# A change to a kernel

A Trainium2 kernel in raw Bass. Each change is traced through the code before it is run; then its result is given, and at the end why.

## The inputs

From the reference program:

~~~python
kernel_name = 'mk_seq_preln_d1_jaxref_r8_46ca5b'
_drawn_inputs = setup_inputs
def setup_inputs(seed: int=0):
    np.random.seed(seed)
    _w = jnp.asarray
    def _L0_attn_setup():
        import jax, jax.numpy as jnp
        import numpy as np
        D_MODEL = 128
        N_HEADS = 16
        D_HIDDEN = 512
        BATCH = 2
        N_CTX = 256
        def _split_heads(t, n_heads):
            B, S, D = t.shape
            return t.reshape(B, S, n_heads, D // n_heads).transpose(0, 2, 1, 3)
        key = jax.random.key(seed)
        ks = jax.random.split(key, 4)
        scale = 0.02
        x = jax.random.normal(ks[0], (BATCH, N_CTX, D_MODEL), dtype=jnp.float32)
        Wk = jax.random.normal(ks[1], (D_MODEL, D_MODEL), dtype=jnp.float32) * scale
        bk = jnp.zeros((D_MODEL,), dtype=jnp.float32)
        Wv = jax.random.normal(ks[2], (D_MODEL, D_HIDDEN), dtype=jnp.float32) * scale
        bv = jnp.zeros((D_HIDDEN,), dtype=jnp.float32)
        Wf = jax.random.normal(ks[3], (D_HIDDEN, D_MODEL), dtype=jnp.float32) * scale
        bf = jnp.zeros((D_MODEL,), dtype=jnp.float32)
        return {'x': x, 'Wk': Wk, 'bk': bk, 'Wv': Wv, 'bv': bv, 'Wf': Wf, 'bf': bf}
    _L0_attn_in = _L0_attn_setup()
    def _L0_ffn_setup():
        import jax, jax.numpy as jnp
        import numpy as np
        B, N, DIM = (2, 256, 128)
        HEADS, DIM_HEAD, EXPERTS = (8, 64, 8)
        SCALE = DIM_HEAD ** (-0.5)
        key = jax.random.key(seed)
        ks = jax.random.split(key, 6)
        dim_inner = HEADS * DIM_HEAD
        return {'x': jax.random.normal(ks[0], (B, N, DIM), jnp.float32), 'w_q': jax.random.normal(ks[1], (DIM, dim_inner), jnp.float32) * 0.02, 'w_k': jax.random.normal(ks[2], (DIM, dim_inner), jnp.float32) * 0.02, 'w_gate': jax.random.normal(ks[3], (DIM, HEADS * EXPERTS), jnp.float32) * 0.02, 'value_experts': jax.random.normal(ks[4], (EXPERTS, HEADS, DIM, DIM_HEAD), jnp.float32) * 0.02, 'output_experts': jax.random.normal(ks[5], (EXPERTS, HEADS, DIM_HEAD, DIM), jnp.float32) * 0.02}
    _L0_ffn_in = _L0_ffn_setup()
    _d = {'L0_attn_x': _L0_attn_in['x'], 'L0_attn_Wk': _L0_attn_in['Wk'], 'L0_attn_bk': _L0_attn_in['bk'], 'L0_attn_Wv': _L0_attn_in['Wv'], 'L0_attn_bv': _L0_attn_in['bv'], 'L0_attn_Wf': _L0_attn_in['Wf'], 'L0_attn_bf': _L0_attn_in['bf'], 'L0_ffn_w_q': _L0_ffn_in['w_q'], 'L0_ffn_w_k': _L0_ffn_in['w_k'], 'L0_ffn_w_gate': _L0_ffn_in['w_gate'], 'L0_ffn_value_experts': _L0_ffn_in['value_experts'], 'L0_ffn_output_experts': _L0_ffn_in['output_experts']}
    _x0 = _d['L0_attn_x']
    _d['L0_attn_x'] = jax.random.normal(jax.random.fold_in(jax.random.key(seed), 1), (8, 512, 128), dtype=_x0.dtype)
    del _x0
    return _d
def setup_inputs(seed=0):
    import zlib
    import numpy as np
    out = dict(_drawn_inputs(seed))
    spreads = {'L0_attn_bk': (0.0, 0.8), 'L0_attn_bv': (0.0, 0.738), 'L0_attn_bf': (0.0, 0.1)}
    factors = {'L0_attn_Wk': 8.0,
     'L0_attn_Wv': 8.0,
     'L0_attn_Wf': 5.086,
     'L0_ffn_w_q': 8.0,
     'L0_ffn_w_k': 8.0,
     'L0_ffn_w_gate': 8.0,
     'L0_ffn_value_experts': 8.0,
     'L0_ffn_output_experts': 8.0}
    for name, (base, spread) in spreads.items():
        noise = np.random.default_rng([zlib.crc32(name.encode()), seed]).standard_normal(out[name].shape)
        drawn = base * np.exp(spread * noise) if base else spread * noise
        out[name] = jnp.asarray(drawn.astype(out[name].dtype))
    for name, factor in factors.items():
        out[name] = (out[name] * factor).astype(out[name].dtype)
    return out
~~~

## The kernel

This version passes the check below. Parts that the changes do not touch are left out, as marked.

~~~python
import concourse.bass as bass
from concourse import mybir
from contextlib import ExitStack
F32 = mybir.dt.float32
F32R = mybir.dt.float32r
BF16 = mybir.dt.bfloat16
U32 = mybir.dt.uint32
ALU = mybir.AluOpType
ACT = mybir.ActivationFunctionType
AX = mybir.AxisListType
B, S, D = 8, 512, 128
P = 128
T = S // P
E = 8
HEADS = {"A": 16, "F": 8}
DV = {"A": 32, "F": 64}
GROUPS = 4
HG = {k: HEADS[k] // GROUPS for k in "AF"}
SPLIT_AT = 2
STAGES = 3
TILES = (((3, 0),), ((1, 0), (0, 256)), ((2, 0),))
EXP_LN = "natural_log_exp_and_others"
UNITS = {k: GROUPS * STAGES * HG[k] for k in "AF"}
NST = GROUPS * STAGES
DH = D // HEADS["A"]
SLICES = T
PARTS = 3
STACK = PARTS * PARTS * DH
KROWS = 96
NEG, POS = -3.0e38, 3.0e38
JUNK = 3
STEPS = {"A": 4, "F": 3}
EPS = 1e-5
SCALE = 0.125
RESTACK = {"A": 2 * PARTS + 1, "F": 2}
SENDS = 12
WRITES = 2 * PARTS
MROWS = {"A": PARTS, "F": 2}
BANK = {("F", "xT", 0): 0, ("F", "gate", 0): 1, ("F", "gmT", 0): 1, ("A", "xT", 0): 0, ("A", "K", 0): 1,
        ("F", "acc", 0): 1, ("F", "out", 0): 0, ("A", "W", 0): 1}
BANK.update({("F", "qk", u): u % 2 for u in range(8)})
BANK.update({("F", "moe1", u): u % 4 for u in range(T * E)})
BANK.update({(k, "T", g): 0 for k in "AF" for g in range(GROUPS)})
BANK.update({("A", "V", t): 2 + t % 2 for t in range(T)})
VALUES = [(2 * p + t, e) for p in range(T // 2) for e in range(E) for t in range(2)]
VALUES_AT = {p: range(*r) for p, r in enumerate(((0, 0), (0, 12), (12, 22), (22, T * E)))}
MAX_FROM, NEGATE_AT, TRANSPOSE_AT = 20, 27, 30
N_MAX = 2 * STAGES * HG["F"]
MAX_AT = {MAX_FROM + n: range(N_MAX * n // (T * E - MAX_FROM), N_MAX * (n + 1) // (T * E - MAX_FROM))
          for n in range(T * E - MAX_FROM)}
def choices(n):
    return sum(e > 0 for t, e in VALUES[:n])
def place(phases):
    at, u = {}, 0
    for phase, steps, first, units in phases:
        at.update({(phase, n): [] for n in range(steps)})
        for m in range(units):
            at[phase, first + m * (steps - first) // units].append(u)
            u += 1
    assert u == T * E
    return at
FIRST_AT = 12
FIRST = {FIRST_AT + n: (n,) for n in range(STAGES * HG["A"])}
OUTPUTS = place([("F", UNITS["F"], 14, 8), ("pre", STAGES * HG["A"], 0, 6), ("A", UNITS["A"], 0, 18)])
def build(nc, x, wk, bk, wv, bv, wf, bf, wq, wkf, wg, ve, oe, ident, consts, out):
    ctx = ExitStack()
    with ctx:
        def sb(name, shape, dt=F32):
            return ctx.enter_context(nc.sbuf_tensor(name, shape, dt))
        sems = []
        def sem(name):
            sems.append(ctx.enter_context(nc.semaphore(name)))
            return sems[-1]
        wk_h, wk_l = sb("wk_h", [P, D], F32R), sb("wk_l", [P, D], F32R)
        wv_h, wv_l = sb("wv_h", [P, S], F32R), sb("wv_l", [P, S], F32R)
        wq_h, wq_l = sb("wq_h", [P, S], F32R), sb("wq_l", [P, S], F32R)
        wkf_h, wkf_l = sb("wkf_h", [P, S], F32R), sb("wkf_l", [P, S], F32R)
        wg_h, wg_l = sb("wg_h", [P, 64], F32R), sb("wg_l", [P, 64], F32R)
        ve_h, ve_l = sb("ve_h", [P, E, S], F32R), sb("ve_l", [P, E, S], F32R)
        oe_sb = sb("oe_sb", [P, 4 * E, D])
        wf_sb = sb("wf_sb", [P, GROUPS, D])
        hots = sb("hots", [P, 2, E, S], BF16)
        ident_sb = sb("ident_sb", [P, P])
        ident_b = sb("ident_b", [P, P], BF16)
        mask = sb("mask", [P, S], BF16)
        bk_sb = sb("bk_sb", [P, 1])
        bv_sb = sb("bv_sb", [P, S])
        bf_sb = sb("bf_sb", [P, D])
        rank = sb("rank", [P, E])
        half = sb("half", [P, T])
        x_sb = sb("x_sb", [P, T, D])
        xn = {k: sb(f"xn{k}", [P, T, D]) for k in "AF"}
        x1 = sb("x1", [P, T, D])
        xh, xl = sb("xh", [P, S], F32R), sb("xl", [P, S], F32R)
        s1q, s1k = sb("s1q", [P, 8, S], F32R), sb("s1k", [P, 8, S], F32R)
        s2q, s2k = sb("s2q", [P, 8, S], F32R), sb("s2k", [P, 8, S], F32R)
# ... lines 97 to 101 left out
        at = sb("at", [P, 2, S])
# ... lines 103 to 124 left out
        def part(n):
            return pt[:, (2, 3, 6)[n // 2], :].bitcast(BF16)[:, (n % 2) * S:(n % 2) * S + S]
        def by_head(ap):
            return ap.rearrange("p (a e) -> p a e", e=E)
        def bank(name):
            return ctx.enter_context(nc.psum_tensor(name, [P, S], F32))
# ... lines 131 to 134 left out
        parts_d = {n: nc.dram_tensor(f"parts_{n}", (PARTS, DH, HEADS["A"], S), BF16).ap() for n in "qk"}
        zeros_d = nc.dram_tensor("zeros_d", (4, 4096), F32).ap()
        ones_d = nc.dram_tensor("ones_d", (2, 4096), F32).ap()
        onesb_d = nc.dram_tensor("onesb_d", (PARTS, 8192), BF16).ap()
        hot_d = nc.dram_tensor("hot_d", (64, S), BF16).ap()
# ... lines 140 to 143 left out
        cst = sem("cst")
        cleared = {n: sem(f"cleared_{n}") for n in ("sp", "pe", "act", "pool", "dve")}
        y_out = sem("y_out")
        first_of_batch = len(sems)
# ... lines 148 to 175 left out
        moe1_ready, based, chosen, vf = (sem(n) for n in ("moe1_ready", "based", "chosen", "vf"))
        hot_out, at_done, at_used = sem("hot_out"), sem("at_done"), sem("at_used")
        hots_in = [sem("hots_in0"), sem("hots_in1")]
        acc_copied, out_ready, y_done = (sem(n) for n in ("acc_copied", "out_ready", "y_done"))
        numbers = [s.num for s in sems[first_of_batch:]]
# ... lines 181 to 183 left out
        GS = 7
        def each_batch(name, eng, first, body, last):
            def meet():
                eng.drain().then_inc(arrived, 1)
                if name == "sp":
                    eng.wait_ge(arrived, 5)
                    eng.sem_clear(per_batch)
                    for go in cleared.values():
                        eng.sem_inc(go, 1)
                eng.wait_ge(cleared[name], 1)
                eng.sem_clear(cleared[name])
            first()
            meet()
            with eng.Fori(0, B - 1) as i:
                body(i)
                meet()
            last(B - 1)
        @block.sync
        def _(sp):
# ... lines 203 to 213 left out
            sp.dma_start(ks[STACK:STACK + PARTS], onesb_d.rearrange("p (h n) -> p h n", n=S)).then_inc(cst, 16)
            sp.dma_start(bf_sb[:], bf.partition_broadcast(P)).then_inc(w_in[1], 16)
            sp.dma_start(bv_sb[:], bv.partition_broadcast(P)).then_inc(w_in[1], 16)
            sp.dma_start(wf_sb[:], wf.rearrange("p (g d) -> p g d", d=D)).then_inc(w_in[1], 16)
            sp.sem_inc(y_out, 16)
            def parts_to_dram(name):
                first_part, ready = {"q": (0, (q1, q2, q3)), "k": (PARTS, (k1, k2, k3))}[name]
                for m in range(PARTS):
                    sp.wait_ge(ready[m], 1)
                    sp.dma_start(parts_d[name][m].rearrange("d h n -> h d n"), part(first_part + m)
                                 ).then_inc(parts_out, 16)
            def restack_a(g):
                n_rows, h = PARTS * DH, slice(g * HG["A"], (g + 1) * HG["A"])
                for m in range(PARTS):
                    r = slice(m * n_rows, (m + 1) * n_rows)
                    sp.dma_start(ks[r, h], parts_d["k"].rearrange("m d h n -> (m d) h n")[:, h]
                                 ).then_inc(restacked_a[g], 16)
                    sp.dma_start(qs[r, h], parts_d["q"][m:m + 1, :, h].to_broadcast([PARTS, DH, HG["A"], S])
                                 ).then_inc(restacked_a[g], 16)
                sp.dma_start(qs[STACK:STACK + PARTS, h],
                             zeros_d[0:3].bitcast(BF16).rearrange("p (h n) -> p h n", n=S)[:, h]
                             ).then_inc(restacked_a[g], 16)
            def restack_f():
                sp.dma_start(s2q[64:66].bitcast(F32), zeros_d[0:2].rearrange("p (h n) -> p h n", n=S)
                             ).then_inc(restacked, 16)
                sp.dma_start(s2k[64:66].bitcast(F32), ones_d.rearrange("p (h n) -> p h n", n=S)
                             ).then_inc(restacked, 16)
                for p in range(4):
                    if p == 2:
                        hots_to_dram()
                    sp.wait_ge(qk_lo, 2 * p + 2)
                    qh, ql, kh, kl = (pt[:, 4 * (p % 2) + n, :] for n in range(4))
                    for ab in range(2):
                        r, h = slice(64 * ab, 64 * ab + 64), 2 * p + ab
                        for dst, src in ((s1q[0:64, h], qh), (s1q[64:128, h], ql), (s1k[0:64, h], kh),
                                         (s1k[64:128, h], kh), (s2q[0:64, h], qh), (s2k[0:64, h], kl)):
                            sp.dma_start(dst.bitcast(F32), src[r]).then_inc(pair_sent[p % 2], 16)
            def maxima_rows(k, g):
                sp.wait_ge(t_done[k], g + 1)
                for m in range(MROWS[k]):
                    if k == "A":
                        dst, src = qs[STACK + m:STACK + m + 1, 4 * g:4 * g + 4], mt_a[16 * m:16 * m + 16, g % 2]
                    else:
                        dst = s2q[64 + m:65 + m, 2 * g:2 * g + 2].bitcast(F32)
                        src = mt_f[8 * m:8 * m + 8, g % 2]
                    sp.dma_start(dst.rearrange("o h (t n) -> o (h t) n", n=P), src).then_inc(mrow[k][g % 2], 16)
            def attention_a(beside):
                for g in range(GROUPS):
                    maxima_rows("A", g)
                    if beside and g == 1:
                        repeat_hots(3)
            def hots_to_dram():
                sp.wait_ge(gmt_done, 1)
                sp.dma_start(hot_d, gmt[:]).then_inc(hot_out, 16)
            def repeat_hots(p):
                if p == 0:
                    sp.wait_ge(hot_out, 16)
                elif p >= 2:
                    sp.wait_ge(at_done, (p - 1) * E)
                for a in range(2):
                    row = hot_d[(2 * p + a) * E:(2 * p + a + 1) * E].rearrange("e n -> (e n)")
                    sp.dma_start(hots[64 * a:64 * a + 64, p % 2].rearrange("p e n -> p (e n)"),
                                 row.partition_broadcast(64)).then_inc(hots_in[p % 2], 16)
            def store(i):
                sp.wait_ge(y_done, 1)
                dst = out[i] if isinstance(i, int) else out[bass.ds(i, 1)].rearrange("o s d -> (o s) d")
                sp.dma_start(dst.rearrange("(t p) d -> p t d", p=P), y_sb.rearrange("p (t d) -> p t d", d=D)).then_inc(y_out, 16)
            def store_landed():
                sp.wait_ge(y_out, 16)
                sp.sem_clear(y_out)
            def first():
                parts_to_dram("q")
                parts_to_dram("k")
                sp.wait_ge(parts_out, 16 * WRITES)
                for g in range(GROUPS):
                    restack_a(g)
                for dst, src in ((raw["wq"], wq), (raw["wkf"], wkf), (raw["wg"], wg),
                                 (ve_raw, ve.rearrange("p (e n) -> p e n", n=S))):
                    sp.dma_start(dst, src).then_inc(w_in[2], 16)
                attention_a(False)
                sp.wait_ge(split_hi, 6)
                sp.wait_ge(split_lo, 6)
                sp.dma_start(oe_sb[:], oe.rearrange("p (c d) -> p c d", d=D)).then_inc(oe_in, 16)
            def body(i):
                sp.dma_start(x_sb[:], x[bass.ds(i + 1, 1)].rearrange("o (t p) d -> p (o t) d", p=P)).then_inc(x_in, 16)
                restack_f()
                store_landed()
                maxima_rows("F", 0)
                maxima_rows("F", 1)
                parts_to_dram("q")
                repeat_hots(0)
                parts_to_dram("k")
                maxima_rows("F", 2)
                sp.wait_ge(parts_out, 16 * WRITES)
                for g in range(GROUPS):
                    if g == 2:
                        maxima_rows("F", 3)
                    sp.wait_ge(s_ready["F"], (g + 1) * STAGES * HG["F"])
                    restack_a(g)
                    if g == 0:
                        repeat_hots(1)
                repeat_hots(2)
                attention_a(True)
                store(i)
            def last(i):
                restack_f()
                store_landed()
                maxima_rows("F", 0)
                maxima_rows("F", 1)
                repeat_hots(0)
                repeat_hots(1)
                maxima_rows("F", 2)
                maxima_rows("F", 3)
                repeat_hots(2)
                repeat_hots(3)
                store(i)
                sp.wait_ge(y_out, 16)
            each_batch("sp", sp, first, body, last)
        @block.tensor
        def _(pe):
            mm = nc.tensor.matmul
            def mm3(dst, lh, ll, rh, rl):
                mm(dst, lh, rh, start=True, stop=False)
                mm(dst, ll, rh, start=False, stop=False)
                return mm(dst, lh, rl, start=False, stop=True)
            def free(banks, k, name, n, drained):
                b = BANK[(k, name, n)]
                if banks[b] is not None:
                    pe.wait_ge(*banks[b])
                banks[b] = drained
                return ps_m[b]
            def transposed(banks, k):
                dst = free(banks, k, "xT", 0, (xl_done[k], 1))
                for t in range(T):
                    pe.wait_ge(ln_xn[k], t + 1)
                    last = nc.tensor.transpose(dst[:, t * P:t * P + P], xn[k][:, t, :], ident_sb[:])
                last.then_inc(xt_ready[k], 1)
            def keys_a(banks):
                pe.wait_ge(xl_done["A"], 1)
                dst = free(banks, "A", "K", 0, (kf, 1))
                mm3(dst[:], wk_h[:], wk_l[:], xh[:], xl[:]).then_inc(k_ready, 1)
            def values_a(banks, beside):
                if beside:
                    pe.wait_ge(exp_done["F"], UNITS["F"])
                for t in range(T):
                    dst = free(banks, "A", "V", t, (va, t + 1))
                    r = slice(t * P, t * P + P)
                    mm3(dst[:], xh[:, r], xl[:, r], wv_h[:], wv_l[:]).then_inc(v_ready, 1)
# ... lines 362 to 378 left out
            def expert_values(banks, pair):
                for n in VALUES_AT[pair]:
# ... lines 381 to 384 left out
                    for u in MAX_AT.get(n, ()):
# ... lines 386 to 388 left out
                        if m == 0:
                            pe.wait_ge(pair_sent[g], 16 * SENDS)
                        max_unit("F", g, m, True)
                    if n == TRANSPOSE_AT:
                        maxima_transposed(banks, "F", 0)
            def gates_transposed(banks):
                dst = free(banks, "F", "gmT", 0, (gmt_done, 1))
                pe.wait_ge(gt_ready, 1)
                for t in range(T):
                    last = nc.tensor.transpose(dst[:].bitcast(BF16)[0:64, t * P:t * P + P], hot_b[:, t, :], ident_b[:])
                last.then_inc(gt_made, 1)
            def score(k, dst, h, rows, cols):
                (l1, l2), (r1, r2) = rows, cols
                if k == "A":
                    return mm(dst, l1[0:KROWS, h, l2], r1[0:KROWS, h, r2], start=True, stop=True)
                mm(dst, l1[0][:, h, l2], r1[0][:, h, r2], start=True, stop=False)
                return mm(dst, l1[1][0:KROWS, h, l2], r1[1][0:KROWS, h, r2], start=False, stop=True)
            Q = {"A": qs, "F": (s1q, s2q)}
            KK = {"A": ks, "F": (s1k, s2k)}
            def tile(n, m=1):
                return slice(n * P, (n + m) * P)
            def max_unit(k, g, n, beside):
                j, part_ = n // STAGES, n % STAGES
                h, u = g * HG[k] + j, g * STAGES * HG[k] + n
                if u >= 2:
                    pe.wait_ge(max_done[k], u - 1)
                elif k == "A" and beside:
                    pe.wait_ge(max_done["F"], UNITS["F"])
                dst = ps_max[u % 2]
                if part_ == 0:
                    last = score(k, dst[:], h, (Q[k], tile(3)), (KK[k], slice(0, S)))
                elif part_ == 1:
                    score(k, dst[:, 0:256], h, (Q[k], tile(1)), (KK[k], tile(0, 2)))
                    n0 = P if k == "A" else 2 * P
# ... lines 423 to 426 left out
            def maxima_transposed(banks, k, g):
                dst = free(banks, k, "T", g, (t_done[k], g + 1))
                pe.wait_ge(neg_ready[k], g + 1)
                if k == "A":
                    nc.tensor.transpose(dst[:].bitcast(BF16)[0:48, 0:P], nm_a[:, g % 2, :], ident_b[:]
                                        ).then_inc(t_ready[k], 1)
                else:
                    nc.tensor.transpose(dst[0:16, 0:P], nm_f[:, g % 2, :], ident_sb[:]).then_inc(t_ready[k], 1)
            def score_unit(k, g, s, j):
                u, h = (g * STAGES + s) * HG[k] + j, g * HG[k] + j
                if u >= 2:
                    pe.wait_ge(exp_done[k], u - 1)
                elif k == "A":
                    pe.wait_ge(va, T)
                else:
                    pe.wait_ge(chosen, choices(T * E))
                dst = ps_exp[u % 2]
                if s == 0:
                    last = score(k, dst[:], h, (KK[k], tile(0)), (Q[k], slice(0, S)))
                elif s == 1:
                    last = score(k, dst[:, 0:384], h, (KK[k], tile(1)), (Q[k], tile(1, 3)))
                else:
# ... lines 449 to 452 left out
            def weigh(k, n, beside):
                g, s, w = n // STAGES, n % STAGES, DV[k]
                pe.wait_ge(causal[k], n + 1)
                if s == 0:
                    if g >= 2:
                        pe.wait_ge(sums_out[k], g - 1)
                    elif k == "A" and beside:
                        pe.wait_ge(sums_out["F"], g + GROUPS - 1)
                blocks = {0: [(0, 0, 0, S)], 1: [(1, 1, 0, 384)], 2: [(2, 2, P, 384), (3, 3, 0, P)]}[s]
# ... lines 462 to 467 left out
            def product(u):
                pe.wait_ge(at_done, u + 1)
                mm(ps_m[1][:], oe_sb[:, u], at[:, u % 2], start=u == 0, stop=u == T * E - 1).then_inc(at_used, 1)
            def outputs(banks, phase, n):
                for u in OUTPUTS[phase, n]:
                    if u == 0:
                        free(banks, "F", "acc", 0, (acc_copied, 1))
                    if u >= 1:
                        product(u - 1)
            def outputs_end(banks):
                product(T * E - 1)
                dst = free(banks, "F", "out", 0, (y_done, 1))
                pe.wait_ge(acc_copied, 1)
                for t in range(T):
                    last = nc.tensor.transpose(dst[:, t * P:t * P + P], at[:, 0, t * P:t * P + P], ident_sb[:])
                last.then_inc(out_ready, 1)
            def maxima_ahead(step):
                if step == FIRST_AT:
                    pe.wait_ge(restacked_a[0], 16 * RESTACK["A"])
                for n in FIRST.get(step, ()):
                    max_unit("A", 0, n, True)
            def attention(banks, k, beside):
                n_units = STAGES * HG[k]
                for g in range(2):
                    if k == "F" or g == 0 and beside:
                        continue
                    pe.wait_ge(restacked_a[g], 16 * RESTACK["A"])
                    for n in range(n_units):
                        max_unit(k, g, n, beside)
                        if beside:
                            outputs(banks, "pre", n)
                        if g == 1 and n == n_units // 2 - 1:
                            maxima_transposed(banks, k, 0)
                if k == "F" and beside:
                    transposed(banks, "A")
                for g in range(GROUPS):
                    if k == "F" and g + 2 < GROUPS:
                        pe.wait_ge(pair_sent[g], 2 * 16 * SENDS)
                    elif g + 2 < GROUPS:
                        pe.wait_ge(restacked_a[g + 2], 16 * RESTACK["A"])
                    pe.wait_ge(mrow[k][g % 2], 16 * MROWS[k] * (g // 2 + 1))
                    for s in range(STAGES):
                        n = g * STAGES + s
                        for j in range(HG[k]):
                            score_unit(k, g, s, j)
                            if g + 2 < GROUPS:
                                max_unit(k, g + 2, s * HG[k] + j, beside)
                            if k == "F" or beside:
                                outputs(banks, k, n * HG[k] + j)
                            if k == "F" and beside:
                                maxima_ahead(n * HG[k] + j)
                            if s == 1 and j == 0 and g + 1 < GROUPS:
                                maxima_transposed(banks, k, g + 1)
                        if n > 0:
                            if n == 1 and k == "F":
                                pe.wait_ge(vf, T)
                            weigh(k, n - 1, beside)
                        if n == 0 and k == "F" and beside:
                            keys_a(banks)
                weigh(k, NST - 1, beside)
            def project_back(banks):
                dst = free(banks, "A", "W", 0, (x1_done, 1))
                for g in range(GROUPS):
                    for t in range(T):
                        if g == 0 and t == 0:
                            pe.wait_ge(gelu_done, 1)
                        elif g == GROUPS - 1:
                            pe.wait_ge(gelu_done, 2 + t)
                        last = mm(dst[:, t * P:t * P + P], osb[:, g, t * P:t * P + P], wf_sb[:, g],
                                  start=g == 0 and t == 0, stop=g == GROUPS - 1 and t == T - 1)
                last.then_inc(w_ready, 1)
            def first():
# ... lines 540 to 544 left out
                keys_a(banks)
                values_a(banks, False)
                pe.wait_ge(cst, 16 * 4)
                pe.wait_ge(set_v, 4)
                pe.wait_ge(set_p, 4)
                attention(banks, "A", False)
                pe.wait_ge(w_in[1], 16 * 3)
                project_back(banks)
# ... lines 553 to 557 left out
            def experts(banks, next_batch):
                project_f(banks)
                attention(banks, "F", next_batch)
            def body(i):
                banks = [None] * 4
                experts(banks, True)
                values_a(banks, True)
                attention(banks, "A", True)
                outputs_end(banks)
                project_back(banks)
            def last(i):
                banks = [None] * 4
                experts(banks, False)
                for phase, n in OUTPUTS:
                    if phase != "F":
                        outputs(banks, phase, n)
                outputs_end(banks)
            each_batch("pe", pe, first, body, last)
        @block.scalar
        def _(act):
            copy = lambda dst, src: nc.scalar.activation(dst, src, ACT.Copy)
            def x_high(k):
                act.wait_ge(xt_ready[k], 1)
                copy(xh[:], ps_m[BANK[(k, "xT", 0)]][:]).then_inc(xh_done[k], 1)
            def q_part0():
                act.wait_ge(xt_ready["A"], 1)
                copy(part(0), ps_m[BANK[("A", "xT", 0)]][:]).then_inc(q1, 1)
                x_high("A")
            def q_part1():
                act.wait_ge(q_r, 1)
                copy(part(1), rest).then_inc(q2, 1)
            def k_part0():
                act.wait_ge(k_ready, 1)
                act.wait_ge(q3, 1)
                nc.scalar.activation(rest, ps_m[BANK[("A", "K", 0)]][:], ACT.Identity,
                                     bias=bk_sb[:, 0:1]).then_inc(kf, 1)
                act.wait_ge(kf, 1)
                copy(part(3), rest).then_inc(k1, 1)
            def k_part1():
                act.wait_ge(k_r, 1)
                copy(part(4), rest).then_inc(k2, 1)
            def maxima(k, g):
                act.wait_ge(t_ready[k], g + 1)
                src = ps_m[BANK[(k, "T", g)]]
                if g >= 2:
                    act.wait_ge(mrow[k][g % 2], 16 * MROWS[k])
                if k == "A":
                    copy(mt_a[:, g % 2, :], src[:].bitcast(BF16)[0:48, 0:P]).then_inc(t_done[k], 1)
                else:
                    copy(mt_f[:, g % 2, :], src[0:16, 0:P]).then_inc(t_done[k], 1)
            def sums(k, g, beside):
                act.wait_ge(pv_done[k], (g + 1) * STAGES)
                if k == "A" and beside:
                    act.wait_ge(at_done, (g + 1) * E)
                copy(osb[:, g], ps_o[g % 2][:]).then_inc(sums_out[k], 1)
            def denominators(k, g, n):
                j, part_ = n // STAGES, n % STAGES
                u = g * STAGES * HG[k] + n
                act.wait_ge(max_done[k], u + 1)
                for t, c0 in TILES[part_]:
                    e, c = masked[:, u % JUNK, c0:c0 + (t + 1) * P], 4 * j + t
                    last = nc.scalar.activation(e, e, ACT.Exp, bias=low[:, g % 2, c:c + 1], scale=-1.0,
                                                accum_out=den[:, g % 2, c:c + 1])
                last.then_inc(den_done[k], 1)
            def logs(k, g, beside):
                c = 4 * HG[k]
                act.wait_ge(den_done[k], (g + 1) * STAGES * HG[k])
                if g >= 2:
                    act.wait_ge(neg_step[k], STEPS[k] * (g - 2) + 1)
                elif k == "A" and beside:
                    act.wait_ge(neg_step["F"], STEPS["F"] * (g + 2) + 1)
                nc.scalar.activation(lnd[:, g % 2, 0:c], den[:, g % 2, 0:c], ACT.Ln).then_inc(ln_done[k], 1)
            def attention(k, beside):
                n_units = STAGES * HG[k]
                for g in range(2):
                    if k == "F" or g == 1 or not beside:
                        for n in range(n_units):
                            denominators(k, g, n)
                            if g == 1 and n == (4 if k == "F" else n_units // 2 - 1):
                                maxima(k, 0)
                        logs(k, g, beside)
                if k == "F":
                    for sent in pair_sent:
                        act.wait_ge(sent, 2 * 16 * SENDS)
                    if beside:
                        q_part0()
                for g in range(GROUPS):
                    if g == SPLIT_AT and k == "A" and not beside:
                        expert_weights_high()
                    for s in range(STAGES):
                        n = g * STAGES + s
                        if n >= 2:
                            act.wait_ge(pv_done[k], n - 1)
                        for j in range(HG[k]):
                            u, m = n * HG[k] + j, s * HG[k] + j
                            act.wait_ge(s_ready[k], u + 1)
                            c0, c1 = ((0, S), (0, 384), (P, S))[s]
                            nc.scalar.activation(pt[:, (n % 2) * 4 + j, 0:c1 - c0], ps_exp[u % 2][:, c0:c1],
                                                 ACT.Exp).then_inc(exp_done[k], 1)
                            if m > 0 and g + 2 < GROUPS:
                                denominators(k, g + 2, m - 1)
                            elif m == 0 and 1 <= g and g + 1 < GROUPS:
                                denominators(k, g + 1, n_units - 1)
                                logs(k, g + 1, beside)
                            if k == "F" and beside:
                                for first in FIRST.get(u - 1, ()):
                                    denominators("A", 0, first)
                            if s == 1 and j == 0 and g + 1 < GROUPS:
                                maxima(k, g + 1)
                        if s == 0 and g > 0:
                            sums(k, g - 1, beside)
                        if k == "F" and beside:
                            if n == 0:
                                q_part1()
                            elif n == 1:
                                k_part0()
                            elif n == 2:
                                k_part1()
                if k == "F":
                    sums(k, GROUPS - 1, beside)
                    if beside:
                        for first in FIRST[NST * HG[k] - 1]:
                            denominators("A", 0, first)
                        logs("A", 0, True)
            def gelu():
                g = GROUPS - 1
# ... lines 684 to 689 left out
            def experts(next_batch):
                x_high("F")
                act.wait_ge(gate_ready, 1)
                nc.scalar.activation(g_s, ps_m[BANK[("F", "gate", 0)]][:, 0:256], ACT.Exp, scale=-1.0
                                     ).then_inc(gate_exp, 1)
                for u in range(8):
                    act.wait_ge(qk_ready, u + 1)
                    if u % 2 == 0 and u >= 4:
                        act.wait_ge(pair_sent[u // 2 % 2], 16 * SENDS)
                    nc.scalar.activation(pt[:, 4 * (u // 2 % 2) + 2 * (u % 2)].bitcast(F32R),
                                         ps_m[BANK[("F", "qk", u)]][:], ACT.Copy,
                                         scale=(SCALE, 1.0)[u % 2]).then_inc(qk_hi, 1)
                    if u % 2 == 1:
                        for n in VALUES_AT[u // 2]:
                            t, e = VALUES[n]
                            if e == 0:
                                act.wait_ge(moe1_ready, n + 1)
                                copy(val[:, t], ps_m[BANK[("F", "moe1", n)]][:]).then_inc(based, 1)
                    if u == 3:
                        act.wait_ge(gt_made, 1)
                        copy(gmt[:], ps_m[BANK[("F", "gmT", 0)]][:].bitcast(BF16)[0:64, 0:S]).then_inc(gmt_done, 1)
                        act.wait_ge(zabs_made, 1)
                        nc.scalar.activation(zabs[:], zabs[:], ACT.Exp, scale=-1.0).then_inc(soft_made, 1)
                        act.wait_ge(soft_made, 1)
                        nc.scalar.activation(zabs[:], zabs[:], ACT.Ln, bias=1.0).then_inc(soft_made, 1)
                attention("F", next_batch)
            def outputs_end():
                act.wait_ge(at_used, T * E)
                copy(at[:, 0], ps_m[BANK[("F", "acc", 0)]][:]).then_inc(acc_copied, 1)
            def expert_weights_high():
                act.wait_ge(w_in[2], 16 * 4)
                for dst, name in ((wq_h, "wq"), (wkf_h, "wkf"), (wg_h, "wg")):
                    copy(dst[:], raw[name]).then_inc(split_hi, 1)
                copy(ve_h[:], ve_raw).then_inc(split_hi, 1)
            def first():
                nc.scalar.preload_act_table_set(EXP_LN)
                act.wait_ge(w_in[0], 16 * 4)
                copy(wk_h[:], gflat[:, 0:128]).then_inc(split_hi, 1)
                copy(wv_h[:], gflat[:, 128:640]).then_inc(split_hi, 1)
                q_part0()
                q_part1()
                k_part0()
                k_part1()
                act.wait_ge(split_lo, 2)
                attention("A", False)
                gelu()
            def body(i):
                nc.scalar.preload_act_table_set(EXP_LN)
                experts(True)
                attention("A", True)
                outputs_end()
                gelu()
            def last(i):
                nc.scalar.preload_act_table_set(EXP_LN)
                experts(False)
                outputs_end()
            each_batch("act", act, first, body, last)
        @block.gpsimd
        def _(pool):
            tt = nc.gpsimd.tensor_tensor
            nc.gpsimd.memset(half[:], -0.5).then_inc(set_p, 1)
            def inverse_deviation(k):
                pool.wait_ge(ln_ve[k], 1)
                tt(rstd[:], veps[:], half[:], ALU.pow).then_inc(ln_rs[k], 1)
            def residual():
                pool.wait_ge(ln_xn["A"], T)
                tt(x_sb[:], x_sb[:], xn["A"][:], ALU.add).then_inc(resid, 1)
                pool.wait_ge(resid, 1)
                tt(x_sb[:], x_sb[:], bf_sb[:].unsqueeze(1).to_broadcast([P, T, D]), ALU.add).then_inc(resid, 1)
            def attention(k):
                for n in range(NST):
                    pool.wait_ge(exp_done[k], (n + 1) * HG[k])
                    s0, m = (n % 2) * 4, 2 if n % STAGES == 2 else 1
                    v = pt[:, s0:s0 + HG[k], 0:m * P].rearrange("p h (m c) -> p h m c", c=P)
                    nc.gpsimd.affine_select(out=v, in_=v, compare_op=ALU.is_ge, fill=0.0, base=0,
                                            pattern=[[0, HG[k]], [0, m], [1, P]], channel_multiplier=-1
                                            ).then_inc(causal[k], 1)
            def gated_values():
                for t in range(T):
                    pool.wait_ge(chosen, choices((t // 2 + 1) * 2 * E))
                    v = val[:, t].rearrange("p (h k) -> p h k", k=64)
                    tt(v, v, gmax[:, t * 8:t * 8 + 8].unsqueeze(2).to_broadcast([P, 8, 64]), ALU.mult
                       ).then_inc(vf, 1)
            def first():
                pool.wait_ge(set_p, 1)
                inverse_deviation("A")
                nc.gpsimd.memset(s2q[:].bitcast(F32), 0.0).then_inc(set_p, 1)
                nc.gpsimd.memset(s2k[:].bitcast(F32), 0.0).then_inc(set_p, 1)
                pool.wait_ge(set_v, 2)
                nc.gpsimd.affine_select(out=mask[:, S - P:S], in_=mask[:, S - P:S], compare_op=ALU.is_ge, fill=NEG,
                                        base=0, pattern=[[-1, P]], channel_multiplier=1).then_inc(set_p, 1)
                pool.wait_ge(w_in[1], 16 * 3)
                residual()
                attention("A")
            def experts(next_batch):
                inverse_deviation("F")
                if next_batch:
                    inverse_deviation("A")
                gated_values()
            def body(i):
                experts(True)
                attention("F")
                residual()
                attention("A")
            def last(i):
                experts(False)
                attention("F")
            each_batch("pool", pool, first, body, last)
        @block.vector
        def _(dve):
            v = nc.vector
            def statistics(k, src):
                for t in range(T):
                    v.bn_stats(st[:, t, :], src[:, t, :]).then_inc(ln_st[k], 1)
                for t in range(T):
                    dve.wait_ge(ln_st[k], t + 1)
                    v.bn_aggr(mv[:, t, :], st[:, t, :]).then_inc(ln_mv[k], 1)
                dve.wait_ge(ln_mv[k], T)
                v.tensor_scalar(veps[:], mv[:, :, 1], EPS, None, ALU.add).then_inc(ln_ve[k], 1)
            def normalise(k, src):
                dve.wait_ge(ln_rs[k], 1)
                for t in range(T):
                    v.tensor_scalar(xn[k][:, t, :], src[:, t, :], mv[:, t, 0:1], rstd[:, t:t + 1],
                                    ALU.subtract, ALU.mult).then_inc(ln_xn[k], 1)
            def x_low(k):
                dve.wait_ge(xh_done[k], 1)
                v.tensor_tensor(xl[:], ps_m[BANK[(k, "xT", 0)]][:], xh[:].bitcast(F32), ALU.subtract
                                ).then_inc(xl_done[k], 1)
            def q_rest():
                dve.wait_ge(q1, 1)
                dve.wait_ge(xh_done["A"], 1)
                v.tensor_tensor(rest, ps_m[BANK[("A", "xT", 0)]][:], part(0), ALU.subtract).then_inc(q_r, 1)
                x_low("A")
            def q_part2():
                dve.wait_ge(q2, 1)
                v.tensor_tensor(part(2), rest, part(1), ALU.subtract).then_inc(q3, 1)
            def k_rest():
                dve.wait_ge(k1, 1)
                v.tensor_tensor(rest, rest, part(3), ALU.subtract).then_inc(k_r, 1)
            def k_part2():
                dve.wait_ge(k2, 1)
                v.tensor_tensor(part(5), rest, part(4), ALU.subtract).then_inc(k3, 1)
            def values_a():
                for t in range(T):
                    dve.wait_ge(v_ready, t + 1)
                    v.tensor_tensor(val[:, t], ps_m[BANK[("A", "V", t)]][:], bv_sb[:], ALU.add).then_inc(va, 1)
            def max_unit(k, g, n, beside):
                j, part_ = n // STAGES, n % STAGES
                u = g * STAGES * HG[k] + n
                if u >= JUNK:
                    dve.wait_ge(den_done[k], u - JUNK + 1)
                elif k == "A" and beside:
                    dve.wait_ge(den_done["F"], UNITS["F"])
                dve.wait_ge(max_ready[k], u + 1)
# ... lines 844 to 876 left out
            def outputs(phase, n):
                for u in OUTPUTS[phase, n]:
                    if u >= 2:
                        dve.wait_ge(at_used, u - 1)
                    if u % E == 0:
                        p = u // E
                        dve.wait_ge(hots_in[p % 2], 2 * 16 * (p // 2 + 1))
                        dve.wait_ge(sums_out["F"], u // E + 1)
                    v.tensor_tensor(at[:, u % 2], osb[:, u // E], hots[:, u // E % 2, u % E], ALU.mult
                                    ).then_inc(at_done, 1)
            def outputs_end():
                dve.wait_ge(out_ready, 1)
                v.tensor_tensor(y_sb, ps_m[BANK[("F", "out", 0)]][:],
                                x1[:].rearrange("p t d -> p (t d)"), ALU.add).then_inc(y_done, 1)
            def attention(k, beside):
                n_units = STAGES * HG[k]
                for g in range(2):
                    if k == "F" or g == 0 and beside:
                        continue
                    for n in range(n_units):
                        max_unit(k, g, n, beside)
                        if beside:
                            outputs("pre", n)
                        elif g == 1 and n == 2:
                            negate(k, 0)
                if k == "F" and beside:
                    q_rest()
                for g in range(GROUPS):
                    if g == SPLIT_AT and k == "A" and not beside:
                        expert_weights_low()
                    for s in range(STAGES):
                        n = g * STAGES + s
                        for j in range(HG[k]):
                            u, m = n * HG[k] + j, s * HG[k] + j
                            if g + 2 < GROUPS:
                                max_unit(k, g + 2, m, beside)
                            if k == "F" or beside:
                                outputs(k, u)
                            if k == "F" and beside:
                                for first in FIRST.get(u, ()):
                                    max_unit("A", 0, first, True)
                            if m == 1 and g + 1 < GROUPS:
                                negate(k, g + 1)
                        if k == "F" and beside:
                            if n == 0:
                                q_part2()
                            elif n == 1:
                                k_rest()
                            elif n == 2:
                                k_part2()
            def gate_ops():
                def step(n, ins):
                    ins.then_inc(gate_step, 1)
                def after(n):
                    dve.wait_ge(gate_step, n)
                dve.wait_ge(gate_exp, 1)
                dve.wait_ge(gate_ready, 1)
                v.tensor_reduce(zmax[:], by_head(ps_m[BANK[("F", "gate", 0)]][:, 0:256]), AX.X, ALU.max
                                ).then_inc(gate_exp, 1)
# ... lines 936 to 961 left out
            def log_gates():
                dve.wait_ge(gate_exp, 2)
                v.tensor_scalar(zlow[:], zmax[:], 0.0, None, ALU.min).then_inc(low_gate, 1)
                dve.wait_ge(low_gate, 1)
                v.scalar_tensor_tensor(out=zabs[:], in0=zlow[:], scalar=-2.0, in1=zmax[:], op0=ALU.mult,
                                       op1=ALU.add).then_inc(zabs_made, 1)
            def log_gates_end():
                dve.wait_ge(soft_made, 2)
                v.tensor_tensor(lng[:].rearrange("p (h t) -> p h t", t=T),
                                zlow[:].rearrange("p (t h) -> p h t", t=T),
                                zabs[:].rearrange("p (t h) -> p h t", t=T), ALU.subtract).then_inc(lng_made, 1)
            def experts(next_batch):
                statistics("F", x1)
                normalise("F", x1)
                x_low("F")
                if next_batch:
                    dve.wait_ge(x_in, 16)
                    statistics("A", x_sb)
                    normalise("A", x_sb)
                gates = gate_ops()
                for u in range(8):
                    dve.wait_ge(qk_hi, u + 1)
                    hi = pt[:, 4 * (u // 2 % 2) + 2 * (u % 2)]
                    lo = pt[:, 4 * (u // 2 % 2) + 2 * (u % 2) + 1]
                    v.scalar_tensor_tensor(out=lo.bitcast(F32R), in0=ps_m[BANK[("F", "qk", u)]][:],
                                           scalar=(SCALE, 1.0)[u % 2], in1=hi, op0=ALU.mult, op1=ALU.subtract
                                           ).then_inc(qk_lo, 1)
                    if u < 4:
                        next(gates)
                        next(gates)
                    if u == 0:
                        log_gates()
                    elif u == 5:
                        log_gates_end()
                    if u % 2 == 1:
                        expert_values(u // 2)
            def expert_values(pair):
                for n in VALUES_AT[pair]:
# ... lines 1000 to 1007 left out
                    for u in MAX_AT.get(n, ()):
                        g, m = divmod(u, STAGES * HG["F"])
                        max_unit("F", g, m, True)
                    if n == NEGATE_AT:
                        negate("F", 0)
            def first_layer(beside):
                if beside:
                    dve.wait_ge(y_done, 1)
                dve.wait_ge(w_ready, 1)
                dve.wait_ge(resid, 2)
                v.tensor_tensor(x1[:].rearrange("p t d -> p (t d)"), ps_m[BANK[("A", "W", 0)]][:],
                                x_sb[:].rearrange("p t d -> p (t d)"), ALU.add).then_inc(x1_done, 1)
            def low_half(n, hi, lo, raw):
                dve.wait_ge(split_hi, n + 1)
                v.tensor_tensor(lo[:], raw, hi[:].bitcast(F32), ALU.subtract).then_inc(split_lo, 1)
            def expert_weights_low():
                dve.wait_ge(w_in[2], 16 * 4)
                for n, (hi, lo, name) in enumerate(((wq_h, wq_l, "wq"), (wkf_h, wkf_l, "wkf"), (wg_h, wg_l, "wg"))):
                    low_half(2 + n, hi, lo, raw[name])
                low_half(5, ve_h, ve_l, ve_raw)
            def first():
# ... lines 1029 to 1045 left out
                values_a()
                attention("A", False)
                first_layer(False)
            def body(i):
                experts(True)
                attention("F", True)
                values_a()
                negate("A", 0)
                attention("A", True)
                outputs_end()
                first_layer(True)
            def last(i):
                experts(False)
                attention("F", False)
                for phase, n in OUTPUTS:
                    if phase != "F":
                        outputs(phase, n)
                outputs_end()
            each_batch("dve", dve, first, body, last)
_NAMES = ["x", "wk", "bk", "wv", "bv", "wf", "bf", "wq", "wkf", "wg", "ve", "oe", "ident", "consts"]
def kernel(L0_attn_x, L0_attn_Wk, L0_attn_bk, L0_attn_Wv, L0_attn_bv, L0_attn_Wf, L0_attn_bf,
# ... lines 1067 to 1076 left out
    values = [L0_attn_x, L0_attn_Wk, L0_attn_bk, L0_attn_Wv, L0_attn_bv, wf, L0_attn_bf, L0_ffn_w_q,
              L0_ffn_w_k, L0_ffn_w_gate, ve, oe, np.eye(P, dtype=np.float32), consts]
    nc = bacc.Bacc("TRN2", target_bir_lowering=False, num_devices=1)
    arrays, args = {}, []
    for name, a in zip(_NAMES, values):
        a = np.ascontiguousarray(a)
        arrays[f"in_{name}"] = a
        args.append(nc.dram_tensor(f"in_{name}", a.shape, mybir.dt.from_np(a.dtype), kind="ExternalInput").ap())
    out = nc.dram_tensor("out_0", (B, S, D), F32, kind="ExternalOutput").ap()
# ... lines 1086 to 1089 left out
~~~

## The check

Each version is built for the chip and then run in the instruction-level simulator with its race detector on. The run must end, and the outputs must be finite and agree with the reference within bounds. A version can fail by a data race, a semaphore race, a deadlock, NaN or inf, wrong values, a read of memory that it has not written, or a refusal by the build. The simulator fills memory that was never written with NaN and refuses most reads of bytes that still belong to an earlier tile.

## Change 1, to the kernel above

~~~diff
--- before.py
+++ after.py
@@ -62,6 +62,7 @@
 FIRST_AT = 12
 FIRST = {FIRST_AT + n: (n,) for n in range(STAGES * HG["A"])}
 OUTPUTS = place([("F", UNITS["F"], 14, 8), ("pre", STAGES * HG["A"], 0, 6), ("A", UNITS["A"], 0, 18)])
+HOTS_AT = {("F", 1): 0, ("F", 4): 1, ("A", 0): 2, ("A", 4): 3}
 def build(nc, x, wk, bk, wv, bv, wf, bf, wq, wkf, wg, ve, oe, ident, consts, out):
     ctx = ExitStack()
     with ctx:
@@ -260,20 +261,9 @@
             def attention_a(beside):
                 for g in range(GROUPS):
                     maxima_rows("A", g)
-                    if beside and g == 1:
-                        repeat_hots(3)
             def hots_to_dram():
                 sp.wait_ge(gmt_done, 1)
                 sp.dma_start(hot_d, gmt[:]).then_inc(hot_out, 16)
-            def repeat_hots(p):
-                if p == 0:
-                    sp.wait_ge(hot_out, 16)
-                elif p >= 2:
-                    sp.wait_ge(at_done, (p - 1) * E)
-                for a in range(2):
-                    row = hot_d[(2 * p + a) * E:(2 * p + a + 1) * E].rearrange("e n -> (e n)")
-                    sp.dma_start(hots[64 * a:64 * a + 64, p % 2].rearrange("p e n -> p (e n)"),
-                                 row.partition_broadcast(64)).then_inc(hots_in[p % 2], 16)
             def store(i):
                 sp.wait_ge(y_done, 1)
                 dst = out[i] if isinstance(i, int) else out[bass.ds(i, 1)].rearrange("o s d -> (o s) d")
@@ -301,7 +291,6 @@
                 maxima_rows("F", 0)
                 maxima_rows("F", 1)
                 parts_to_dram("q")
-                repeat_hots(0)
                 parts_to_dram("k")
                 maxima_rows("F", 2)
                 sp.wait_ge(parts_out, 16 * WRITES)
@@ -310,9 +299,6 @@
                         maxima_rows("F", 3)
                     sp.wait_ge(s_ready["F"], (g + 1) * STAGES * HG["F"])
                     restack_a(g)
-                    if g == 0:
-                        repeat_hots(1)
-                repeat_hots(2)
                 attention_a(True)
                 store(i)
             def last(i):
@@ -320,12 +306,8 @@
                 store_landed()
                 maxima_rows("F", 0)
                 maxima_rows("F", 1)
-                repeat_hots(0)
-                repeat_hots(1)
                 maxima_rows("F", 2)
                 maxima_rows("F", 3)
-                repeat_hots(2)
-                repeat_hots(3)
                 store(i)
                 sp.wait_ge(y_out, 16)
             each_batch("sp", sp, first, body, last)
@@ -756,14 +738,25 @@
                 tt(x_sb[:], x_sb[:], xn["A"][:], ALU.add).then_inc(resid, 1)
                 pool.wait_ge(resid, 1)
                 tt(x_sb[:], x_sb[:], bf_sb[:].unsqueeze(1).to_broadcast([P, T, D]), ALU.add).then_inc(resid, 1)
-            def attention(k):
+            def attention(k, beside=True):
                 for n in range(NST):
+                    if beside and (k, n) in HOTS_AT:
+                        repeat_hots(HOTS_AT[k, n])
                     pool.wait_ge(exp_done[k], (n + 1) * HG[k])
                     s0, m = (n % 2) * 4, 2 if n % STAGES == 2 else 1
                     v = pt[:, s0:s0 + HG[k], 0:m * P].rearrange("p h (m c) -> p h m c", c=P)
                     nc.gpsimd.affine_select(out=v, in_=v, compare_op=ALU.is_ge, fill=0.0, base=0,
                                             pattern=[[0, HG[k]], [0, m], [1, P]], channel_multiplier=-1
                                             ).then_inc(causal[k], 1)
+            def repeat_hots(p):
+                if p == 0:
+                    pool.wait_ge(hot_out, 16)
+                elif p >= 2:
+                    pool.wait_ge(at_done, (p - 1) * E)
+                for a in range(2):
+                    row = hot_d[(2 * p + a) * E:(2 * p + a + 1) * E].rearrange("e n -> (e n)")
+                    pool.dma_start(hots[64 * a:64 * a + 64, p % 2].rearrange("p e n -> p (e n)"),
+                                 row.partition_broadcast(64)).then_inc(hots_in[p % 2], 16)
             def gated_values():
                 for t in range(T):
                     pool.wait_ge(chosen, choices((t // 2 + 1) * 2 * E))
@@ -780,7 +773,7 @@
                                         base=0, pattern=[[-1, P]], channel_multiplier=1).then_inc(set_p, 1)
                 pool.wait_ge(w_in[1], 16 * 3)
                 residual()
-                attention("A")
+                attention("A", False)
             def experts(next_batch):
                 inverse_deviation("F")
                 if next_batch:
@@ -794,6 +787,8 @@
             def last(i):
                 experts(False)
                 attention("F")
+                repeat_hots(2)
+                repeat_hots(3)
             each_batch("pool", pool, first, body, last)
         @block.vector
         def _(dve):
~~~

### Trace

1. The hunks, in order.
 - `HOTS_AT` is added: keys (phase, n), values p = 0..3.
 - sp `attention_a`: `repeat_hots(3)` at g == 1 is removed, and the sp definition of `repeat_hots` goes too.
 - sp `body`: `repeat_hots(0)`, `(1)` and `(2)` are removed.
 - sp `last`: all four calls are removed.
 - Pool `attention` gains `beside=True` and calls `repeat_hots` before its `exp_done` wait. A Pool `repeat_hots` is defined. It touches `hot_d`, `hots` slot p % 2, `hot_out`, `at_done` and `hots_in[p % 2]`.
 - Pool `first`: `attention("A", False)`.
 - Pool `last`: `repeat_hots(2)` and `(3)` after `attention("F")`.

2. Names and operands. `HEADS`-style module constants are visible inside `build`, so `HOTS_AT` resolves. The Pool `repeat_hots` is a local of the Pool function and is bound before `each_batch` calls anything. No sp call of `repeat_hots` remains. The DMA is DRAM to SBUF, with `hot_d` BF16 and `hots` BF16, so no cast is involved. Each one fills 64 partitions with 8 × 512 × 2 = 8192 contiguous bytes. The destination steps partitions in dim 0 only, and the repeated rows are on the source side, which may broadcast. By the Trainium skill's DMA page, plain DMAs may be issued from GpSimd. Nothing is allocated, and the scratch for descriptors is a fixed carveout.

3. How often does each p run? In `body`, Pool runs `attention("F")` with beside True: n = 1 gives p = 0 and n = 4 gives p = 1. Then `attention("A")`: n = 0 gives p = 2 and n = 4 gives p = 3. In `last`, F gives 0 and 1, and the explicit calls give 2 and 3. In `first`, beside is False, so no copy is issued before any `hot_d` exists. Every batch with an F phase therefore gets two DMAs per p, and `hots_in[0]` and `hots_in[1]` each end at 4 × 16 = 64.

4. The consumer's schedule. F has 24 steps, and `14 + m * 10 // 8` puts u = 0..7 at steps 14, 15, 16, 17, 19, 20, 21, 22. "pre" has 12 steps and u = 8..13 at 0, 2, 4, 6, 8, 10. "A" has 48 steps and u = 14.. at `m * 48 // 18` = 0, 2, 5, 8, ...; u = 24 (m = 10) falls at step 26. DVE waits `hots_in` at u = 0 (slot 0, 32), u = 8 (slot 1, 32), u = 16 (slot 0, 64) and u = 24 (slot 1, 64).

5. Can p = 0 block Pool for ever? Pool stands at `pool.wait_ge(hot_out, 16)` before F n = 1. `hot_out` comes from `hots_to_dram` in `restack_f` at p == 2, behind `gmt_done`. ACT gives that in `experts` at u == 3 after `gt_made`, which PE gives from `gt_ready`. None of the printed lines needs `causal["F"]`, which Pool withholds here. Some lines of the gate work are left out, but it stands before the F attention on all engines. The old order had the same copy before u = 0; the new one issues it by n = 1, and DVE first needs it at step 14, which is n = 7.

6. Can p = 2 block Pool? It waits `at_done` ≥ 8 before A n = 0. The eighth increment is u = 7 at F step 22. That step needs slot 0 at 32 (issued at F n = 1), `sums_out["F"]` ≥ 1, and `at_used` ≥ 6. PE makes `product(5)` when it reaches u = 6 at step 21. ACT's first F sum needs `pv_done` 3, behind causal 3, already issued. Pool has by then issued all twelve F selects, so it holds nothing these steps require. `residual()` before it waits for `ln_xn["A"]`, produced in DVE's `experts`, and for `resid` 1, its own first add.

7. Can p = 3 form a cycle in A? Pool waits `at_done` ≥ 16 before select n = 4. The sixteenth increment is u = 15, at DVE step 2 of A, in n = 0. The wait there is `at_used` ≥ 14: `product(13)` is issued when PE handles u = 14 at step 0. ACT at n = 0 does not wait on `pv_done`. Thus DVE gets through step 2 with no causal value above those Pool has issued. What of the "pre" entries? u = 8 needs slot 1 at 32, issued at F n = 4 without a further wait, and `sums_out["F"]` ≥ 2. Then u = 16 at step 5 needs p = 2, issued at A n = 0, and u = 24 at step 26 needs p = 3, issued before n = 4's select. Of `at_done`, ACT's `sums("A", 1)` needs 16, and the one for g = 2 needs 24, reached at step 24. The chain is acyclic.

8. `last`. After F, DVE runs u = 8..15 on slot 1, then u = 16 wants slot 0 at 64. Pool's p = 2 needs `at_done` 8, already reached; p = 3 needs 16, reached by u = 15 before u = 16 waits. Both are satisfied.

9. Overwriting a slot. Does p = 2 write slot 0 while DVE reads u ≤ 7? `(p - 1) * E` = 8, and each `at_done` increment is attached to the `tensor_tensor` that reads the slot, so all eight reads are complete. For p = 3 the count 16 covers u = 8..15 of slot 1. For p = 0 and p = 1 the earlier readers belong to the preceding batch, and `meet` (drain, `arrived` 5, `cleared`) lies between.

10. Could a `hots_in` wait be met by the wrong increments? The skill's DMA page warns that two DMAs in flight on one semaphore mix counts. For 32 both DMAs of p = 0 must be complete, since those of p = 2 are issued only after `at_done` 8, itself behind the 32 wait. The same holds for slot 1 with 16. The 64 wait requires all four. Their unordered completion on the Pool queue does not matter.

11. `hot_d` and the clear. Pool waits `hot_out` 16 before p = 0, and p = 1..3 are issued later by Pool, so the DRAM rows have landed. The next batch's `hots_to_dram` follows `meet`; DVE had waited for 64 on both slots, so the reads of `hot_d` were over. SP clears `per_batch` after all five arrive; Pool's wait for `hot_out` and DVE's waits for `hots_in` precede their arrivals, so no increment is outstanding.

12. The waits SP lost: `hot_out` 16, `at_done` 8 and `at_done` 16. Did later SP DMAs lean on them? `maxima_rows("A", 0)` waits `t_done["A"]` 1, which descends from `negate("A", 0)`, issued by DVE after the whole F attention and thus after eight `at_done`. `maxima_rows("A", 2)` needs `t_done` 3, behind `negate("A", 2)` at DVE step 13, later than u = 15. `hot_out` protected the read of `gmt`; its next printed write is in the following batch, behind `meet`. The placement of `gmt` is in left-out lines, so an alias cannot be checked, but Pool now takes that wait before F select 1, so later `weigh` steps inherit it.

13. Pool's neighbours. The DMA writes `hots`, while the selects work on `pt`; no bytes are shared. VectorE in a 2-port mode can hold back descriptor writing, which the skill describes as a stall until the instruction ends, not a lock between waits. It costs time only.

14. Weighing. No certain fault was met. The riskiest new access is the p = 3 copy into slot 1 amid the A selects, and `pool.wait_ge(at_done, (p - 1) * E)`, with u = 15 placed at A step 2, closes both its overwrite and its deadlock. What remains is the unseen aliasing of `gmt` and some builder detail. The forecast is a pass.

Verdict before the run: it passes the check (chance of passing: 89 in 100).

### Result

The version failed with a semaphore race.

~~~text
SemaphoreRace: Pool (I-3191) drains, which waits for semaphore $208 hots_in0 to reach 128, the software DGE's count for the DMAs it queued on it, but the semaphore is at 64 after being decremented or cleared without a dma_reset: on hardware Pool is still waiting (dma_reset the semaphore before clearing it).
~~~

## Trying a fix

The message belongs to Pool's `eng.drain()` in `meet`. The change made `repeat_hots` use `pool.dma_start`, so the software DGE counts the increments on `hots_in`. Each loop pass queues p = 0 and p = 2 on `hots_in[0]`, two DMAs of 16 each: 64. SP's `eng.sem_clear(per_batch)` zeroes the semaphore but not that count. The next pass brings the semaphore to 64 and the count to 128, the message's two values. `hots_in[1]`, with p = 1 and p = 3, has the same fault. The repair must reset both counts after Pool's drain and before the clear, while no engine still waits on them. Making Pool the engine that waits for `arrived` 5 puts reset, clear and release in one program order. No other printed DMA is issued by Pool.

~~~diff
--- before.py
+++ after.py
@@ -187,6 +187,8 @@
             def meet():
                 eng.drain().then_inc(arrived, 1)
-                if name == "sp":
+                if name == "pool":
                     eng.wait_ge(arrived, 5)
+                    for s in hots_in:
+                        eng.dma_reset(range(s.num, s.num + 1))
                     eng.sem_clear(per_batch)
                     for go in cleared.values():
~~~

All five drains precede the resets, so Pool's count is met and DVE has passed its waits. Pool then starts each batch with count and semaphore both at 0, and the following drain expects 64. SP still waits for its `cleared` semaphore like the other engines, but Pool now raises it. The risks are the argument form of `dma_reset`, given a range of one number per semaphore, and a check on which engine clears the range, whose definition is left out. A pass is likelier than not. Chance of passing: 72 in 100.

The patched version passed the check.

The run confirms that `dma_reset` before the clear, with Pool leading `meet`, satisfies the check; the patched version was not run on a chip. The patch cures the fault and keeps every copy on Pool. SP gives up leading `meet`. "must reset both counts after Pool's drain" is more than the message asks: it says only "before clearing it", and no run tested another order or the move alone. That `per_batch` holds `hots_in` rests on a left-out line.

## Why change 1 failed

The deciding rule comes from the message: dma_reset the semaphore before clearing it. Before the change `repeat_hots` used `sp.dma_start`, which is hardware DGE by the Trainium skill's DMA page, and no printed DMA was Pool's, so a bare `sem_clear` left no software count behind. The message says Pool would still be waiting on hardware; no chip run shows it.

The trace in hindsight. Step 11 fell short: "Pool's wait for `hot_out` and DVE's waits for `hots_in` precede their arrivals, so no increment is outstanding." The increments had indeed landed, but the step took that as enough for a safe clear. It did not ask what `eng.drain()` means on an engine that now owns software-generated DMAs. Step 9 likewise used "drain, `arrived` 5, `cleared`" only as an ordering barrier.

Step 2 approved the DMA on Pool by operands, dtype and queue, and did not carry the change of DGE kind to `meet()`. Step 3 had the needed total, 64 per slot and batch, but stopped at one batch. Setting two trips of `eng.Fori(0, B - 1)` beside `eng.sem_clear(per_batch)` reveals the mismatch to anyone who knows the message's rule. Step 14 therefore ranked the risks wrongly: it named the p = 3 copy as the riskiest access and left only the aliasing of `gmt` and "some builder detail", while the fault lay in clearing a semaphore that Pool's DMAs increment.

The total in step 3 and the barrier order in step 9 hold, and the patched version relies on both.

To carry over. When Pool issues a DMA, as after a move from SP or ACT, check whether its completion semaphore is cleared or decremented without a dma_reset before a later drain of Pool, and carry the queued total past that point, over two trips where it lies in a loop.
